# A change to a kernel

A Trainium2 kernel in raw Bass. Each change is traced through the code before it is run; then its result is given, and at the end why.

## The inputs

From the reference program:

~~~python
kernel_name = 'mk_gnn_preln_d4_gnn_r64_7e463f'
~~~

The reference program's inputs, by name, type and shape:

~~~text
x: float32 [100000, 64]
src: int32 [25000]
dst: int32 [25000]
edge_attr_16: float32 [25000, 16]
edge_attr_32: float32 [25000, 32]
edge_weight: float32 [25000]
L0_gnn_W_msg1: float32 [80, 16]
L0_gnn_b_msg1: float32 [16]
L0_gnn_W_skip1: float32 [64, 16]
L0_gnn_b_skip1: float32 [16]
L0_gnn_W_msg2: float32 [32, 16]
L0_gnn_b_msg2: float32 [16]
L0_gnn_W_skip2: float32 [16, 16]
L0_gnn_b_skip2: float32 [16]
L0_gnn_W_lin3: float32 [16, 64]
L0_gnn_b_lin3: float32 [64]
L1_gnn_W1: float32 [64, 160]
L1_gnn_b1: float32 [64]
L1_gnn_W2: float32 [64, 64]
L1_gnn_b2: float32 [64]
L1_gnn_w_ih: float32 [192, 64]
L1_gnn_w_hh: float32 [192, 64]
L1_gnn_b_ih: float32 [192]
L1_gnn_b_hh: float32 [192]
L2_gnn_W: float32 [11, 64, 64]
L2_gnn_bias: float32 [64]
L3_gnn_t: float32 [1]
~~~

## The kernel

This version passes the check below. Parts that the changes do not touch are left out, as marked.

~~~python
from contextlib import ExitStack, nullcontext
from math import comb, factorial
import concourse.bass as bass
from concourse import mybir
F32 = mybir.dt.float32
I32 = mybir.dt.int32
U32 = mybir.dt.uint32
ALU = mybir.AluOpType
ACT = mybir.ActivationFunctionType
AX = mybir.AxisListType
P = 128
N, D, E = 100000, 64, 25000
TILES = -(-E // P)
EP = TILES * P
PAD = (1 << 17) - 1
DIGITS = [(0, 6), (6, 6), (12, 5)]
GROUP = 7
GROUPS = TILES // GROUP
NO_ROW = 1 << 20
assert N < PAD and GROUPS * GROUP == TILES and GROUPS % 2 == 0
BANK = 512
NP, NC = 125, 16
CHUNKS = N // (NP * NC)
assert CHUNKS % 2 == 0 and CHUNKS * NP * NC == N
class Stage:
# ... lines 26 to 29 left out
    def sb(self, name, shape, dt=F32):
        return self.ctx.enter_context(self.nc.sbuf_tensor(f"{self.name}_{name}", shape, dt))
# ... lines 32 to 36 left out
    def sem(self, name):
        self.sems.append(self.nc.alloc_semaphore(f"{self.name}_{name}"))
        return self.sems[-1]
# ... lines 40 to 46 left out
        eng.wait_ge(sem, value)
        if not isinstance(value, int):
            eng.sem_inc(self.passed, 1)
class Chain:
    def __init__(self, stage, eng, sem):
        self.stage, self.eng, self.sem, self.n, self.base = stage, eng, sem, 0, 0
    def link(self, ins):
        self.n += 1
        ins.then_inc(self.sem, 1)
        self.stage.gate(self.eng, self.sem, self.base + self.n)
def halves(eng, count, body):
    body(0, True, False)
    with eng.Fori(1, count - 1) as i:
        body(i, False, False)
    body(count - 1, False, True)
def identity(st, eng, tile, sem):
    eng.memset(tile[:, :], 0.0).then_inc(sem, 1)
    eng.wait_ge(sem, 1)
    eng.affine_select(out=tile[:, :], in_=tile[:, :], compare_op=ALU.not_equal, fill=1.0, base=0,
                      pattern=[[-1, P]], channel_multiplier=1).then_inc(sem, 1)
def zero_pieces(*tables):
    pieces = []
    for z in tables:
        flat = z.rearrange("n w -> (n w)")
        size, at = flat.shape[0], 0
        while at < size:
            part = min(size - at, P * 4096)
            lanes = P if part % P == 0 else 125
            assert part % lanes == 0
            pieces.append((flat[at:at + part].rearrange("(p n) -> p n", p=lanes), lanes, part // lanes))
            at += part
    return pieces
def scatter_rows(nc, index, rows, width, table, bound):
    def attach(st):
        slot_i = [st.sb(f"move_i{h}", [P, GROUP], U32) for h in (0, 1)]
        slot_r = [st.sb(f"move_r{h}", [P, GROUP, width]) for h in (0, 1)]
        filled, sent = st.sem("move_filled"), [st.sem(f"move_sent{h}") for h in (0, 1)]
        def run(pool):
            def body(i, first, last):
                for h in (0, 1):
                    if not first:
                        st.gate(pool, sent[h], i * (16 * GROUP))
                    g = (2 * i + h) * GROUP
                    pool.tensor_copy(slot_i[h][:, :], index[:, bass.ds(g, GROUP)])
                    pool.tensor_copy(slot_r[h][:, :, :], rows[:, bass.ds(g, GROUP), :]).then_inc(filled, 1)
                    st.gate(pool, filled, 2 * i + h + 1)
                    for j in range(GROUP):
                        pool.indirect_dma_start(
                            table, bass.IndirectOffsetOnAxis(ap=slot_i[h][:, j:j + 1], axis=0),
                            slot_r[h][:, j, :], None, bounds_check=bound, oob_is_err=False).then_inc(sent[h], 16)
            halves(pool, GROUPS // 2, body)
            for h in (0, 1):
# ... lines 99 to 104 stand in the diff
        slot_r = [st.sb(f"move_r{h}", [P, GROUP, width]) for h in (0, 1)]
        filled, got = st.sem("move_filled"), [st.sem(f"move_got{h}") for h in (0, 1)]
        half = GROUPS // 2
        def run(pool):
            def take(i, h):
                st.gate(pool, got[h], (i + 1) * (16 * GROUP))
                pool.tensor_copy(found[:, bass.ds((2 * i + h) * GROUP, GROUP), :], slot_r[h][:, :, :])
            def body(i, first, last):
                for h in (0, 1):
                    if not first:
                        take(i - 1, h)
                    pool.tensor_copy(slot_i[h][:, :], index[:, bass.ds((2 * i + h) * GROUP, GROUP)]).then_inc(filled, 1)
                    st.gate(pool, filled, 2 * i + h + 1)
                    for j in range(GROUP):
                        pool.indirect_dma_start(slot_r[h][:, j, :], None, table,
                                                bass.IndirectOffsetOnAxis(ap=slot_i[h][:, j:j + 1], axis=0)).then_inc(got[h], 16)
            halves(pool, half, body)
            for h in (0, 1):
                take(half - 1, h)
        return run
    return attach
class NextEdge:
    def __init__(self, st, nc):
        self.nc = nc
        self.up, self.wrap = st.sb("shift_up", [P, P]), st.sb("shift_wrap", [P, P])
        self.moved, self.wrapped = st.ps("next_moved", [P, TILES]), st.ps("next_wrapped", [P, TILES])
        self.const, self.done = st.sem("shift_consts"), st.sem("next_done")
    def pool(self, pool):
        for tile in (self.up, self.wrap):
            pool.memset(tile[:, :], 0.0).then_inc(self.const, 1)
        pool.wait_ge(self.const, 2)
        for tile, base in ((self.up, -1), (self.wrap, P - 1)):
            pool.affine_select(out=tile[:, :], in_=tile[:, :], compare_op=ALU.not_equal, fill=1.0, base=base,
                               pattern=[[-1, P]], channel_multiplier=1).then_inc(self.const, 1)
    def tensor(self, pe, value):
        pe.wait_ge(self.const, 4)
        self.nc.tensor.matmul(self.moved[:, :], self.up[:, :], value, start=True, stop=True)
        self.nc.tensor.matmul(self.wrapped[:, :], self.wrap[:, :], value, start=True, stop=True).then_inc(self.done, 1)
    def vector(self, ch, out):
        ch.eng.wait_ge(self.done, 1)
        ch.link(self.nc.vector.tensor_copy(out[:, :], self.moved[:, :]))
        ch.link(self.nc.vector.tensor_tensor(out[:, 0:TILES - 1], out[:, 0:TILES - 1], self.wrapped[:, 1:], ALU.add))
SRC, DST, WGT, EA16, EA32, REC = 0, 1, 2, 3, 19, 52
NARROW = 4
class Sort:
    def __init__(self, nc, name, width, key, ping, pong, inputs):
        self.nc, self.name, self.width, self.key, self.inputs = nc, name, width, key, inputs
        self.ctx = ExitStack()
        self.rec = self.ctx.enter_context(nc.sbuf_tensor(f"{name}_records", [P, TILES, width], F32))
# ... lines 154 to 159 stand in the diff
        shift, bits = DIGITS[n]
        bins_n = 1 << bits
        st = Stage(nc, f"{self.name}_ranks{n}")
        onehot = st.sb("onehot", [P, bins_n, TILES])
        count = st.sb("count", [P, bins_n, TILES])
        bins = st.sb("bins", [P, bins_n])
        digit_i = st.sb("digit_i", [P, TILES], I32)
        digit, rank = st.sb("digit", [P, TILES]), st.sb("rank", [P, TILES])
        inbin, base, upto = (st.sb(x, [P, bins_n]) for x in ("inbin", "base", "upto"))
        below, ones = st.sb("below", [P, P]), st.sb("ones", [P, P])
        zero = st.sb("zero", [P, 4096])
        sums = st.ps("sums", [P, 2 * bins_n])
        loaded, blank, consts, step, counted, summed, zeroed, cleared = (
            st.sem(x) for x in ("loaded", "blank", "consts", "step", "counted", "summed", "zeroed", "cleared"))
        rec_key = rec[:, :, key].bitcast(I32)
        full, rest = E // TILES, E % TILES
        wide = self.width == REC
        if n == 0:
            src, dst, weight, ea16, ea32 = self.inputs
            column = st.sb("column", [P, 3, TILES])
        block = st.block()
        @block.sync
        def _(sync):
# ... lines 183 to 189 stand in the diff
                sync.dma_start(to[full:full + 1, 0:rest], a[full * TILES:E].rearrange("(p t) -> p t", p=1)).then_inc(loaded, 16)
            if wide:
                for a, to in ((ea16, rec[:, :, EA16:EA16 + 16]), (ea32, rec[:, :, EA32:EA32 + 32])):
                    sync.dma_start(to[0:full, :, :], a[0:full * TILES, :].rearrange("(p t) w -> p t w", p=full)).then_inc(loaded, 16)
                    sync.dma_start(to[full:full + 1, 0:rest, :], a[full * TILES:E, :].rearrange("(p t) w -> p t w", p=1)).then_inc(loaded, 16)
        n_loads = 1 if n else 10 if wide else 6
        @block.scalar
# ... lines 197 to 209 stand in the diff
                      allow_small_or_imprecise_dtypes=True).then_inc(consts, 1)
            pool.memset(ones[:, :], 1.0).then_inc(consts, 1)
            pool.memset(below[:, :], 1.0).then_inc(consts, 1)
            pool.wait_ge(consts, 3)
            pool.affine_select(out=below[:, :], in_=below[:, :], compare_op=ALU.is_gt, fill=0.0, base=0,
                               pattern=[[1, P]], channel_multiplier=-1).then_inc(consts, 1)
            if zeroes:
                pool.memset(zero[:, :], 0.0).then_inc(zeroed, 1)
        @block.tensor
        def _(pe):
            pe.wait_ge(consts, 4)
            pe.wait_ge(counted, 1)
            nc.tensor.matmul(sums[:, 0:bins_n], below[:, :], inbin[:, :], start=True, stop=True)
            nc.tensor.matmul(sums[:, bins_n:], ones[:, :], inbin[:, :], start=True, stop=True).then_inc(summed, 1)
        @block.vector
        def _(dve):
            link = Chain(st, dve, step).link
            dve.wait_ge(consts, 4)
# ... lines 228 to 234 stand in the diff
                                         ALU.logical_shift_right, ALU.bitwise_and))
            link(nc.vector.tensor_copy(digit[:, :], digit_i[:, :]))
            link(nc.vector.tensor_tensor(onehot[:, :, :], digit[:, None, :].to_broadcast([P, bins_n, TILES]),
                                         bins[:, :, None].to_broadcast([P, bins_n, TILES]), ALU.is_equal))
            flat1 = onehot[:, :, :].rearrange("p b t -> p (b t)")
            flat2 = count[:, :, :].rearrange("p b t -> p (b t)")
            link(nc.vector.tensor_tensor_scan(flat2, flat1, flat1, 0.0, ALU.add, ALU.max))
            link(nc.vector.tensor_copy(upto[:, :], count[:, :, TILES - 1]))
            nc.vector.tensor_copy(inbin[:, 0:1], upto[:, 0:1])
            nc.vector.tensor_tensor(inbin[:, 1:], upto[:, 1:], upto[:, 0:bins_n - 1], ALU.subtract).then_inc(counted, 1)
            dve.wait_ge(summed, 1)
            link(nc.vector.tensor_tensor_scan(base[:, :], sums[:, bins_n:], bins[:, :], 0.0, ALU.add, ALU.bypass))
            link(nc.vector.tensor_tensor(base[:, :], base[:, :], sums[:, bins_n:], ALU.subtract))
            link(nc.vector.tensor_tensor(base[:, :], base[:, :], sums[:, 0:bins_n], ALU.add))
            link(nc.vector.tensor_tensor(base[:, 1:], base[:, 1:], upto[:, 0:bins_n - 1], ALU.subtract))
            link(nc.vector.tensor_tensor(count[:, :, :], count[:, :, :],
                                         base[:, :, None].to_broadcast([P, bins_n, TILES]), ALU.add))
            link(nc.vector.tensor_tensor(count[:, :, :], count[:, :, :], onehot[:, :, :], ALU.mult))
            link(nc.vector.tensor_reduce(rank[:, :], count[:, :, :].rearrange("p b t -> p t b"), AX.X, ALU.add))
            link(nc.vector.tensor_scalar(rank_i[:, :], rank[:, :], -1.0, None, ALU.add))
        st.close()
    def close(self):
        self.ctx.close()
def broadcast(vector, partitions):
    return vector.rearrange("(a n) -> a n", a=1).to_broadcast([partitions, vector.shape[0]])
def by_chunk(table):
    return table[0:N, :].rearrange("(p c j) w -> p c j w", p=NP, c=CHUNKS)
class Norm:
    def __init__(self, st, nc):
        self.st, self.nc = st, nc
        self.total = [st.sb(f"ln_total{h}", [NP, NC]) for h in (0, 1)]
        self.var = [st.sb(f"ln_var{h}", [NP, NC]) for h in (0, 1)]
        self.centred = [st.sb(f"ln_centred{h}", [NP, NC, D]) for h in (0, 1)]
        self.square = [st.sb(f"ln_square{h}", [NP, NC, D]) for h in (0, 1)]
        self.eps = st.sb("ln_eps", [NP, 1])
        self.is_centred, self.is_squared, self.is_var, self.is_std = (
            st.sem(f"ln_{x}") for x in ("centred", "squared", "var", "std"))
    def centre(self, ch, h, x):
        nc = self.nc
        ch.link(nc.vector.tensor_reduce(self.total[h][:, :], x, AX.X, ALU.add))
        ch.link(nc.vector.tensor_scalar(self.total[h][:, :], self.total[h][:, :], -1.0 / D, None, ALU.mult))
        return nc.vector.tensor_tensor(self.centred[h][:, :, :], x, per_node(self.total[h]), ALU.add).then_inc(self.is_centred, 1)
    def square_up(self, act, i, h):
        self.st.gate(act, self.is_centred, 2 * i + h + 1)
        self.nc.scalar.activation(self.square[h][:, :, :], self.centred[h][:, :, :], ACT.Square).then_inc(self.is_squared, 1)
    def variance(self, ch, i, h):
        self.st.gate(ch.eng, self.is_squared, 2 * i + h + 1)
        self.nc.vector.tensor_reduce(self.var[h][:, :], self.square[h][:, :, :], AX.X, ALU.add).then_inc(self.is_var, 1)
    def root(self, act, i, h):
        self.st.gate(act, self.is_var, 2 * i + h + 1)
        self.nc.scalar.activation(self.var[h][:, :], self.var[h][:, :], ACT.Sqrt, bias=self.eps[:, :],
                                  scale=1.0 / D).then_inc(self.is_std, 1)
# ... lines 287 to 326 left out
def node_stage(nc, name, part, beside, ins, outs, units, at_once, cols, weights, biases, setup):
    first_chunk, chunks = part
    st = Stage(nc, f"{name}_{first_chunk}")
    steps = units // at_once
    parts = [(k, n, table, w) for k, (tables, w) in ins.items() for n, table in enumerate(tables)]
# ... lines 332 to 341 left out
    loaded = [st.sem(f"loaded{h}") for h in (0, 1)]
    stored = {k: [st.sem(f"stored_{k}{h}") for h in (0, 1)] for k in outs}
    ready, moved, copied, done, used = (
        st.sem(x) for x in ("source_ready", "transposed", "copied", "multiplied", "product_used"))
    def arrived(eng, i, h):
        st.gate(eng, loaded[h], (i + 1) * (16 * len(parts)))
# ... lines 348 to 373 left out
    def _(sync):
# ... lines 375 to 381 left out
        def load(i, h):
# ... lines 383 to 387 left out
            for k, n, table, w in parts:
                sync.dma_start(tin[k][h][:, :, n * w:(n + 1) * w], by_chunk(table)[:, bass.ds(chunk + first_chunk, 1), :, :]
                               .rearrange("p c j w -> p (c j) w")).then_inc(loaded[h], 16)
        slots(sync, chunks, [(0, load)])
    @block.scalar
    def _(act):
# ... lines 394 to 406 left out
        def store(k):
            def f(i, h):
                st.gate(act, hook["written"][k][0], 2 * i + h + 1)
                act.dma_start(by_chunk(outs[k][0])[:, bass.ds(2 * i + h + first_chunk, 1), :, :].rearrange("p c j w -> p (c j) w"),
# ... lines 411 to 459 left out
def projection_stage(nc, name, part, beside, ins, p_table, q_table, w_msg, w_skip, b_skip, per_unit, normed):
    width = P // per_unit
    def setup(st, tin, tout, bias, arrived, writable, product, used, ready):
        hid = [st.sb(f"hidden{h}", [NP, NC, width]) for h in (0, 1)]
# ... lines 464 to 497 left out
    weights = [(k * width, k * 32 + c, a) for k in range(per_unit) for c, a in ((0, w_msg), (16, w_skip))]
# ... lines 499 to 504 left out
        before = [st.sb(f"before{h}", [NP, NC, D]) for h in (0, 1)]
# ... lines 506 to 532 left out
def order_stage(nc, name, table, key, other, meta, degree=None):
    st = Stage(nc, name)
# ... lines 535 to 541 left out
    loaded, zeroed, keyed, step, made, written = (
        st.sem(n) for n in ("loaded", "zeroed", "keyed", "step", "made", "written"))
    if degree is not None:
        words_a, key_a = st.sb("words_a", [P, TILES, NARROW]), st.sb("key_a", [P, TILES])
        after, deg, start, before = st.sb("after", [P, TILES]), st.sb("deg", [P, TILES]), st.sb("start", [P, 1]), st.sb("before", [1, P + 1])
# ... lines 547 to 551 left out
    rows = table[0:EP, :].rearrange("(t p) w -> p t w", p=P)
# ... lines 553 to 565 left out
    def _(sync):
        with nc.allow_non_contiguous_dma("a few words of each record"):
            sync.dma_start(words[:, :, :], rows[:, :, 0:NARROW]).then_inc(loaded, 16)
            if degree is not None:
                sync.dma_start(words_a[:, :, :], table[0:EP, 0:NARROW].rearrange("(p t) w -> p t w", p=P)).then_inc(loaded, 16)
# ... lines 571 to 590 left out
    def _(dve):
        ch = Chain(st, dve, step)
        dve.wait_ge(loaded, 16 if degree is None else 32)
# ... lines 594 to 629 left out
def by_group(table, g, lo, hi, group=GROUP):
    return table[bass.ds(g * (group * P), group * P), lo:hi].rearrange("(j p) w -> p j w", p=P)
def edge_features_stage(nc, by_dst, w_e1, w_e2, b1, b2, eaw1, eaw2, ea32t):
    st = Stage(nc, "edge_features")
# ... lines 634 to 645 left out
        st.sem(n) for n in ("zeroed", "const", "loaded_w", "packed", "turned", "copied", "multiplied", "added"))
    loaded, stored16, stored32 = ([st.sem(f"{n}{h}") for h in (0, 1)] for n in ("loaded", "stored16_", "stored32_"))
# ... lines 648 to 656 left out
    def _(sync):
# ... lines 658 to 663 left out
        def load(i, h):
            unless_first(sync, i, turned, 2 * i + h - 1)
            sync.dma_start(attr[h][:, :, :], by_group(by_dst, 2 * i + h, EA16, EA16 + 48)).then_inc(loaded[h], 16)
        slots(sync, GROUPS, [(0, load)])
    @block.tensor
    def _(pe):
# ... lines 670 to 684 left out
        slots(pe, GROUPS, [(0, turn), (1, multiply)])
    @block.scalar
    def _(act):
        def copy(i, h):
# ... lines 689 to 695 left out
            act.dma_start(ea32t[:, bass.ds(g * (GROUP * P), GROUP * P)], t32[h][:, :]).then_inc(stored32[h], 16)
# ... lines 697 to 701 left out
        slots(act, GROUPS, [(0, copy), (2, store)])
        for h in (0, 1):
            act.wait_ge(stored32[h], 16 * (GROUPS // 2))
            act.wait_ge(stored16[h], 32 * (GROUPS // 2))
    @block.vector
    def _(dve):
        dve.wait_ge(loaded_w, 16 * (2 * GROUP + 2))
        def pack(i, h):
            st.gate(dve, loaded[h], (i + 1) * 16)
# ... lines 711 to 720 left out
        slots(dve, GROUPS, [(0, pack), (2, add_bias)])
    st.close()
def edge_stage(nc, name, meta, gathers, gathered, width, setup, scatter=None, add=False):
    st = Stage(nc, name)
# ... lines 725 to 727 left out
    index = [st.sb(f"index{h}", [P, len(gathers), GROUP], U32) for h in (0, 1)]
    to = [st.sb(f"to{h}", [P, GROUP], U32) for h in (0, 1)]
    keyslot = [st.sb(f"keyslot{h}", [P, GROUP]) for h in (0, 1)]
    rows = [st.sb(f"rows{h}", [P, GROUP, gathered]) for h in (0, 1)]
    values = [st.sb(f"values{h}", [P, GROUP, width]) for h in (0, 1)]
    same = [st.sb(f"same{h}", [P, GROUP, P]) for h in (0, 1)]
    carry = [st.sb(f"carry{h}", [P, GROUP, P]) for h in (0, 1)]
    sums = [st.sb(f"sums{h}", [P, GROUP, width]) for h in (0, 1)]
# ... lines 736 to 738 left out
        st.sem(n) for n in ("const", "loaded_meta", "index_ready", "to_ready", "key_turned", "same_made",
                            "values_ready", "summed", "sum_copied", "posted", "cleared"))
    got = [st.sem(f"gathered{h}") for h in (0, 1)]
    put = [st.sem(f"scattered{h}") for h in (0, 1)]
    half = GROUPS // 2
    per = 16 * GROUP
    hook = setup(st, dict(m=m, rows=rows, values=values, sums=sums, got=got, values_ready=values_ready,
# ... lines 746 to 758 left out
    def _(pool):
# ... lines 760 to 763 left out
        def gather(i, h, first):
# ... lines 765 to 768 left out
            for n, (table, _, at, wd) in enumerate(gathers):
                for j in range(GROUP):
                    pool.indirect_dma_start(rows[h][:, j, at:at + wd], None, table,
                                            bass.IndirectOffsetOnAxis(ap=index[h][:, n, j:j + 1], axis=0)).then_inc(got[h], 16)
        def send(i, h):
# ... lines 774 to 779 left out
            for j in range(GROUP):
                at = bass.IndirectOffsetOnAxis(ap=to[h][:, j:j + 1], axis=0)
                if add:
                    pool.indirect_dma_start(scatter, at, hook["sent"][h][:, j, :], None, compute_op=ALU.add).then_inc(put[h], 16)
                else:
                    pool.indirect_dma_start(scatter, at, sums[h][:, j, :], None, bounds_check=N - 1,
                                            oob_is_err=False).then_inc(put[h], 16)
# ... lines 787 to 799 left out
    def _(pe):
# ... lines 801 to 812 left out
        def sum_up(i, h, first):
            g = 2 * i + h
            st.gate(pe, values_ready, g + 1)
            for j in range(GROUP):
# ... lines 817 to 820 left out
                nc.tensor.matmul(psum[b][:, 0:width], same[h][:, j, :], values[h][:, j, :], start=True, stop=False)
# ... lines 822 to 824 left out
                nc.tensor.matmul(psum[b][:, 0:width], carry[h][:, j, :], before, start=False, stop=True).then_inc(summed, 1)
# ... lines 826 to 844 left out
    def _(act):
        if "act_start" in hook:
            hook["act_start"](act)
        def body(i, first, last):
            for h in (0, 1):
# ... lines 850 to 863 left out
                for j in range(GROUP):
                    st.gate(act, summed, g * GROUP + j + 1)
                    nc.scalar.activation(sums[h][:, j, :], psum[(h * GROUP + j) % 2][:, 0:width], ACT.Copy).then_inc(copied, 1)
# ... lines 867 to 870 left out
    def _(dve):
# ... lines 872 to 874 left out
        def stage(i, h, first):
# ... lines 876 to 879 left out
            for n, (_, row, _, _) in enumerate(gathers):
                nc.vector.tensor_copy(index[h][:, n, :], mi[:, row, bass.ds(g * GROUP, GROUP)])
            nc.vector.tensor_copy(keyslot[h][:, :], m[:, KEY, bass.ds(g * GROUP, GROUP)]).then_inc(idx_ready, 1)
        def stage_to(i, h, first):
            if not first:
                st.gate(dve, put[h], i * per)
            nc.vector.tensor_copy(to[h][:, :], mi[:, LAST, bass.ds((2 * i + h) * GROUP, GROUP)]).then_inc(to_ready, 1)
        def compare(i, h, first):
# ... lines 888 to 892 left out
            for row, mat in ((KEY, same), (PREV, carry)):
                ins = nc.vector.tensor_tensor(mat[h][:, :, :], turned,
                                              m[:, row, bass.ds(g * GROUP, GROUP)].unsqueeze(2).to_broadcast([P, GROUP, P]),
# ... lines 896 to 920 left out
def conv_edges(nc, name, meta, p_table, eaw, agg):
    def setup(st, c):
# ... lines 923 to 928 left out
        def values(dve, i, h, first):
            st.gate(dve, c["got"][h], (i + 1) * c["per"])
            st.gate(dve, arrived[h], (i + 1) * 16)
            return nc.vector.tensor_tensor(c["values"][h][:, :, :], c["rows"][h][:, :, :], feat[h][:, :, :], ALU.add)
        return {"sync": sync, "values": values}
    edge_stage(nc, name, meta, [(p_table, OTHER, 0, 16)], 16, 16, setup, scatter=agg)
def message_edges(nc, meta, h_table, ea32t, w1t, b1, w2t, b2, agg):
    def setup(st, c):
# ... lines 937 to 953 left out
        def sync(eng, i, h, first):
            if not first:
                st.gate(eng, hidden, 2 * i - 1 + h)
            eng.dma_start(attr[h][:, :], ea32t[:, bass.ds((2 * i + h) * (GROUP * P), GROUP * P)]).then_inc(arrived[h], 16)
        def pe(eng, i, h, first):
# ... lines 959 to 962 left out
            for j in range(GROUP):
                ins = nc.tensor.transpose(pt[:, j * P:(j + 1) * P], c["rows"][h][:, j, :], c["ident"][:, :])
# ... lines 965 to 997 left out
def gru_stage(nc, part, beside, x1, h1, agg, w_iht, w_hht, b_ih, b_hh, x2, h2):
    def setup(st, tin, tout, bias, arrived, writable, product, used, ready):
# ... lines 1000 to 1002 left out
        rest = [st.sb(f"rest{h}", [NP, NC, D]) for h in (0, 1)]
# ... lines 1004 to 1012 left out
        def vector(ch):
# ... lines 1014 to 1029 left out
            def mix(i, h):
# ... lines 1031 to 1034 left out
                ch.link(nc.vector.tensor_tensor(new[h][:, :, :], new[h][:, :, :], rest[h][:, :, :], ALU.mult))
# ... lines 1036 to 1043 left out
        def scalar(act, copies):
            def open_gates(i, h):
# ... lines 1046 to 1048 left out
                nc.scalar.activation(rest[h][:, :, :], gates[h][:, :, D:2 * D], ACT.Sigmoid, scale=-1.0).then_inc(flipped, 1)
# ... lines 1050 to 1061 left out
def cheb_weights_stage(nc, w, taylor):
    st = Stage(nc, "cheb_weights")
    terms = w.shape[0]
    wk, v = st.sb("w", [D, terms, D]), st.sb("v", [D, terms, D])
    loaded, step, stored = st.sem("loaded"), st.sem("step"), st.sem("stored")
    block = st.block()
    @block.sync
    def _(sync):
        sync.dma_start(wk[:, :, :], w.rearrange("k i o -> i k o")).then_inc(loaded, 16)
# ... lines 1071 to 1074 left out
    def _(dve):
        ch = Chain(st, dve, step)
        dve.wait_ge(loaded, 16)
# ... lines 1078 to 1086 left out
def cheb_stage(nc, x2, h2, agg, info, w0, bias_, h3, out):
    def setup(st, tin, tout, bias, arrived, writable, product, used, ready):
# ... lines 1089 to 1097 left out
        def pool(ch):
            def prepare(i, h):
# ... lines 1100 to 1103 left out
                rates = rate[:, bass.ds((2 * i + h) * NC, NC)].unsqueeze(2).to_broadcast([NP, NC, D])
# ... lines 1105 to 1151 left out
LIST = 8
BODY = 2 * GROUP * P
BODIES = EP // BODY
FEW = 2
FINE = 2 * FEW * P
FINES = EP // FINE
NEST = 7
assert FINES % NEST == 0 and FINES * FINE == EP
ZERO_ROW = EP
# ... lines 1161 to 1170 left out
def link_stage(nc, name, source, info, bodies_in, meta, next_list, bodies_out):
    st = Stage(nc, name)
# ... lines 1173 to 1175 left out
        st.sb(n, [P, TILES]) for n in ("next", "dst", "same", "low", "last", "pos", "flag", "tmp", "rank"))
# ... lines 1177 to 1179 left out
    rec = st.sb("records", [P, TILES, LIST])
    blank = st.sb("blank", [P, TILES, LIST])
# ... lines 1182 to 1191 left out
    loaded, const, step, cleared, flagged, ranked, rooted, made, stored, keyed = (
        st.sem(n) for n in ("loaded", "const", "step", "cleared", "flagged", "ranked",
                            "rooted", "made", "stored", "keyed"))
    block = st.block()
    n_loads = 2
    given_rec = st.sb("given_records", [P, TILES, LIST])
    following = NextEdge(st, nc)
    def load(sync):
        rows = source[0:EP, :].rearrange("(t p) w -> p t w", p=P)
        sync.dma_start(given_rec[:, :, :], rows).then_inc(loaded, 16)
        sync.dma_start(given[:, :], bodies_in).then_inc(loaded, 16)
    def fill_and_store(sync):
        sync.dma_start(info.rearrange("(p n) w -> p n w", p=NP), blank_info[:, :, :]).then_inc(cleared, 16)
        if next_list is not None:
            sync.dma_start(next_list.rearrange("(t p) w -> p t w", p=P), blank[:, :, :]).then_inc(cleared, 16)
# ... lines 1207 to 1219 left out
    def _(pool):
# ... lines 1221 to 1224 left out
        pool.memset(blank[:, :, :], 0.0).then_inc(const, 1)
# ... lines 1226 to 1237 left out
        pool.memset(blank[:, :, 0:2], float(PAD)).then_inc(rooted, 1)
        pool.memset(blank[:, :, 4:5], float(ZERO_ROW)).then_inc(rooted, 1)
# ... lines 1240 to 1242 left out
        pool.wait_ge(loaded, 16 * n_loads)
        bodies = pool.value_load(given[0:1, 0:1], min_val=1, max_val=BODIES)
        pool.wait_ge(cleared, 16 if next_list is None else 32)
        for n in range(passes):
            def move(i):
                c = i + bodies * n
                for h in (0, 1):
                    st.gate(pool, staged[h], c + 1)
                    for j in range(GROUP):
                        at = bass.IndirectOffsetOnAxis(ap=slot_i[h][:, j:j + 1], axis=0)
                        if n == 0:
                            pool.indirect_dma_start(info, at, slot_2[h][:, j, :], None, bounds_check=N - 1,
                                                    oob_is_err=False).then_inc(moves[h], 16)
                        elif n == 1:
                            pool.indirect_dma_start(slot_2[h][:, j, :], None, info, at).then_inc(moves[h], 16)
                        else:
                            pool.indirect_dma_start(next_list, at, slot_r[h][:, j, :], None, bounds_check=EP - 1,
                                                    oob_is_err=False).then_inc(moves[h], 16)
# ... lines 1261 to 1274 left out
    def _(dve):
        ch = Chain(st, dve, step)
        link, v = ch.link, nc.vector
        dve.wait_ge(loaded, 16 * n_loads)
# ... lines 1279 to 1281 left out
        for to, w in ((dst[:, :], 1), (m[:, WEIGHT, :], 2), (m[:, WEIGHT2, :], 3), (pointer[:, :], 4)):
# ... lines 1283 to 1304 left out
        def send(index, rows, slots, n):
            def body(i):
                c = i + bodies * n
                for h in (0, 1):
# ... lines 1309 to 1314 left out
                    ins = v.tensor_copy(slot_i[h][:, :], index[:, bass.ds(g, GROUP)])
                    if rows is not None:
                        ins = v.tensor_copy(slots[h][:, :, :], rows[:, bass.ds(g, GROUP), :])
                    ins.then_inc(staged[h], 1)
                if rows is None:
                    for h in (0, 1):
                        st.gate(dve, moves[h], (c + 1) * (16 * GROUP))
                        ins = v.tensor_copy(found[:, bass.ds((2 * i + h) * GROUP, GROUP), :], slot_2[h][:, :, :])
# ... lines 1323 to 1335 left out
        if next_list is not None:
            link(v.tensor_copy(rec[:, :, 3], m[:, WEIGHT2, :]))
# ... lines 1338 to 1340 left out
        link(v.memset(rec[:, :, 5:LIST], 0.0))
        for w, a in ((0, m[:, KEY, :]), (1, dst[:, :]), (2, m[:, WEIGHT, :]), (4, found[:, :, 0])):
            link(v.tensor_copy(rec[:, :, w], a))
# ... lines 1344 to 1356 left out
        send(at_rank, rec, slot_r, 2)
    st.close()
class FirstLink:
    def __init__(self, nc, source, degree, info, meta, next_list, bodies_out):
# ... lines 1361 to 1364 left out
        self.m, self.rec, self.low = sb("meta", [P, META, TILES]), sb("records", [P, TILES, LIST]), sb("low", [P, TILES])
# ... lines 1366 to 1371 left out
    def list_up(self):
        return scatter_rows(self.nc, self.at_rank, self.rec, LIST, self.next_list, EP - 1)
    def begin(self):
        nc, m, low = self.nc, self.m, self.low
        st = Stage(nc, "link1_begin")
        mi = m[:, :, :].bitcast(U32)
        tmp, last, pos, npos, deg = (st.sb(n, [P, TILES]) for n in ("tmp", "last", "pos", "npos", "deg"))
        blank, blank_info = st.sb("blank", [P, TILES, LIST]), st.sb("blank_info", [NP, N // NP, 2])
        loaded, const, filled, step, cleared = (st.sem(n) for n in ("loaded", "const", "filled", "step", "cleared"))
        block = st.block()
        @block.sync
        def _(sync):
            sync.dma_start(m[:, :, :], self.source).then_inc(loaded, 16)
            with nc.allow_non_contiguous_dma("one word of each record"):
                sync.dma_start(deg[:, :], self.degree.rearrange("(t p) -> p t", p=P)).then_inc(loaded, 16)
            sync.wait_ge(filled, 3)
            sync.dma_start(self.info.rearrange("(p n) w -> p n w", p=NP), blank_info[:, :, :]).then_inc(cleared, 16)
            sync.dma_start(self.next_list.rearrange("(t p) w -> p t w", p=P), blank[:, :, :]).then_inc(cleared, 16)
            sync.wait_ge(cleared, 32)
        @block.gpsimd
        def _(pool):
            pool.iota(pos[:, :], pattern=[[P, TILES]], base=0, channel_multiplier=1,
                      allow_small_or_imprecise_dtypes=True).then_inc(const, 1)
            pool.memset(blank[:, :, :], 0.0).then_inc(const, 1)
            pool.memset(blank_info[:, :, :], 0.0).then_inc(const, 1)
            pool.wait_ge(const, 3)
            pool.memset(blank[:, :, 0:2], float(PAD)).then_inc(filled, 1)
            pool.memset(blank[:, :, 4:5], float(ZERO_ROW)).then_inc(filled, 1)
            pool.memset(blank_info[:, :, 0:1], float(ZERO_ROW)).then_inc(filled, 1)
        @block.vector
        def _(dve):
            link, v = Chain(st, dve, step).link, nc.vector
            dve.wait_ge(loaded, 32)
# ... lines 1405 to 1421 left out
    def middle(self):
        nc, m, found, rec = self.nc, self.m, self.found, self.rec
        st = Stage(nc, "link1_middle")
# ... lines 1425 to 1461 left out
        def _(dve):
# ... lines 1463 to 1472 left out
            link(v.tensor_tensor(rec[:, :, 3], m[:, WEIGHT2, :], m[:, WEIGHT2, :], ALU.mult))
            link(v.memset(rec[:, :, 5:LIST], 0.0))
            for w, a in ((0, m[:, KEY, :]), (1, self.at_dst[:, :]), (2, m[:, WEIGHT, :]), (4, found[:, :, 0])):
                link(v.tensor_copy(rec[:, :, w], a))
# ... lines 1477 to 1491 left out
def first_cheb_edges(nc, meta, h_table, taylor, sums_table, target):
    def setup(st, c):
        w1 = st.sb("taylor1", [D, D])
        turned = st.sb("sums_t", [D, GROUP * P])
        sent = [st.sb(f"sent{h}", [P, GROUP, D]) for h in (0, 1)]
# ... lines 1497 to 1524 left out
        def values(eng, i, h, first):
            st.gate(eng, c["got"][h], (i + 1) * c["per"])
            w = c["m"][:, WEIGHT2, bass.ds((2 * i + h) * GROUP, GROUP)].unsqueeze(2).to_broadcast([P, GROUP, D])
            return nc.vector.tensor_tensor(c["values"][h][:, :, :], c["rows"][h][:, :, :], w, ALU.mult)
        def post(eng, i, h, first):
# ... lines 1530 to 1532 left out
            return nc.vector.tensor_copy(sent[h][:, :, :], pr[h][:, 0:GROUP * D].rearrange("p (j w) -> p j w", w=D))
# ... lines 1534 to 1536 left out
        return {"sync_start": lambda eng: eng.dma_start(w1[:, :], taylor[D:2 * D, :]).then_inc(loaded_w, 16),
# ... lines 1538 to 1540 left out
                "values": values, "post": post, "sent": sent}
# ... lines 1542 to 1546 left out
def first_expm_edges(nc, meta, h_table, t, factors, terms_table, target):
    def setup(st, c):
        K1 = factors.shape[1]
        sent = [st.sb(f"sent{h}", [P, GROUP, D]) for h in (0, 1)]
# ... lines 1551 to 1559 left out
        def sync(eng, i, h, first):
            st.gate(eng, c["posted"], 2 * i + h + 1)
            eng.dma_start(by_group(terms_table, 2 * i + h, 0, D), sent[h][:, :, :]).then_inc(stored[h], 16)
        def values(eng, i, h, first):
            st.gate(eng, c["got"][h], (i + 1) * c["per"])
            w = c["m"][:, WEIGHT, bass.ds((2 * i + h) * GROUP, GROUP)].unsqueeze(2).to_broadcast([P, GROUP, D])
            return nc.vector.tensor_tensor(c["values"][h][:, :, :], c["rows"][h][:, :, :], w, ALU.mult)
        def post(eng, i, h, first):
# ... lines 1568 to 1571 left out
            return nc.vector.tensor_scalar(sent[h][:, :, :], c["sums"][h][:, :, :], coef[:, 1:2], None, ALU.mult)
# ... lines 1573 to 1575 left out
        return {"sync_start": sync_start, "vector_start": vector_start, "sync": sync, "sync_end": sync_end,
                "values": values, "post": post, "sent": sent}
    edge_stage(nc, "expm_first", meta, [(h_table, OTHER, 0, D)], D, D, setup, scatter=target, add=True)
def tier_stage(nc, name, meta, bodies_in, before, tables, level, pairs, target, group=GROUP, taylor=None, expm=None):
    st = Stage(nc, name)
# ... lines 1581 to 1585 left out
    index, keyslot, rows, values = two("index", [P, group], U32), two("keyslot", [P, group]), two("rows", [P, group, D]), two("values", [P, group, D])
# ... lines 1587 to 1592 left out
    (const, loaded, staged, key_turned, same_made, values_ready, summed, copied, stored, step, cleared, scaled,
     turned_s, tcopied, product, checked, tested, level_ready, placed, cstep) = (st.sem(n) for n in (
         "const", "loaded", "staged", "key_turned", "same_made", "values_ready", "summed", "sum_copied",
         "stored", "step", "cleared", "scaled", "sums_turned", "turned_copied", "product", "checked", "tested",
         "level_ready", "placed", "coef_step"))
    got, sent, put = ([st.sem(f"{n}{h}") for h in (0, 1)] for n in ("gathered", "sent", "put"))
    if taylor is not None:
# ... lines 1600 to 1603 left out
        n_loads = 3
    else:
# ... lines 1606 to 1609 left out
        n_loads = 5
# ... lines 1611 to 1614 left out
    def levels(eng, run):
        run(0, level, before, tables[0], OTHER)
# ... lines 1617 to 1621 left out
        with eng.Fori(0, 2 * pairs // at_once) as q:
            st.gate(eng, level_ready, at_once * q + 1)
            any_due = eng.value_load(flag[0:1, 0:1], min_val=0, max_val=1)
            with eng.If(any_due > 0):
                for k in range(at_once):
# ... lines 1627 to 1630 left out
                    with eng.If(due > 0) if k else nullcontext():
                        run(n, n + level, tables[k % 2], tables[1 - k % 2], OWN)
# ... lines 1633 to 1638 left out
    def count(eng):
        eng.wait_ge(loaded, 16 * n_loads)
# ... lines 1641 to 1646 left out
    def _(sync):
        sync.dma_start(m[:, :, 0:TILES], meta).then_inc(loaded, 16)
        sync.dma_start(given[:, :], bodies_in).then_inc(loaded, 16)
        if taylor is not None:
            sync.dma_start(v[:, :, :], taylor.rearrange("(k i) o -> i k o", i=D)).then_inc(loaded, 16)
        else:
            for n in (0, 1):
                sync.dma_start(fac[:, n * K1:(n + 1) * K1], broadcast(factors[n, :], P)).then_inc(loaded, 16)
            sync.dma_start(tt[:, :], broadcast(t, P)).then_inc(loaded, 16)
        bodies, over_list = count(sync)
        def run(n, k, source, into, row):
            def body(i):
                c = n * bodies + i
                for h in (0, 1):
                    if taylor is not None:
                        st.gate(sync, copied, c * (2 * group) + (h + 1) * group)
                    else:
                        st.gate(sync, scaled, c * 2 + (h + 1))
                    sync.dma_start(by_group(into, 2 * i + h, 0, D, group), kept[h][:, :, :]).then_inc(stored, 16)
            over_list(body)
        levels(sync, run)
        st.gate(sync, stored, bodies * 32)
    @block.gpsimd
    def _(pool):
# ... lines 1671 to 1675 left out
        def run(n, k, source, into, row):
            def body(i):
                c = n * bodies + i
                st.gate(pool, staged, c + 1)
                for h in (0, 1):
                    for j in range(group):
                        pool.indirect_dma_start(rows[h][:, j, :], None, source,
                                                bass.IndirectOffsetOnAxis(ap=index[h][:, j:j + 1], axis=0)).then_inc(got[h], 16)
            over_list(body)
        levels(pool, run)
        def add(i):
            for h in (0, 1):
                st.gate(pool, sent[h], i + 1)
                for j in range(group):
                    pool.indirect_dma_start(target, bass.IndirectOffsetOnAxis(ap=index[h][:, j:j + 1], axis=0),
                                            rows[h][:, j, :], None, compute_op=ALU.add).then_inc(put[h], 16)
# ... lines 1692 to 1695 left out
    def _(pe):
# ... lines 1697 to 1699 left out
        def run(n, k, source, into, row):
            def body(i):
                c = n * bodies + i
                st.gate(pe, staged, c + 1)
                for h in (0, 1):
                    if h:
                        st.gate(pe, same_made, c * 2 + 1)
                    for j in range(group):
                        ins = nc.tensor.transpose(pkey[:, j * P:(j + 1) * P], keyslot[h][:, j:j + 1].to_broadcast([P, P]), ident[:, :])
                    ins.then_inc(key_turned, 1)
                for h in (0, 1):
                    st.gate(pe, values_ready, c * 2 + h + 1)
                    for j in range(group):
                        tile = h * group + j
                        if tile >= 2:
                            st.gate(pe, copied, c * (2 * group) + (tile - 1))
                        nc.tensor.matmul(psum[tile % 2][:, 0:D], same[h][:, j, :], values[h][:, j, :], start=True, stop=False)
                        if tile:
                            st.gate(pe, copied, c * (2 * group) + tile)
                        prior = sums[h][:, j - 1, :] if j else sums[1 - h][:, group - 1, :]
                        nc.tensor.matmul(psum[tile % 2][:, 0:D], carry[h][:, j, :], prior, start=False, stop=True).then_inc(summed, 1)
                if taylor is None:
                    return
                for h in (0, 1):
                    st.gate(pe, copied, c * (2 * group) + (h + 1) * group)
                    if h:
                        st.gate(pe, tcopied, c * 2 + 1)
                    for j in range(group):
                        ins = nc.tensor.transpose(pt[0:D, j * P:(j + 1) * P], sums[h][:, j, :], ident[:, :])
                    ins.then_inc(turned_s, 1)
                    st.gate(pe, tcopied, c * 2 + h + 1)
                    if h:
                        st.gate(pe, placed, c * 2 + 1)
                    for j in range(group):
                        ins = nc.tensor.matmul(pr[:, j * D:(j + 1) * D], turned[:, j * P:(j + 1) * P],
                                               v[:, bass.ds(k, 1), :].rearrange("i k o -> i (k o)"), start=True, stop=True)
                    ins.then_inc(product, 1)
            over_list(body)
            st.gate(pe, checked, n + 1)
            nc.tensor.matmul(pr[:, 0:1], ones[:, :], some[:, :], start=True, stop=True).then_inc(tested, 1)
        levels(pe, run)
    @block.scalar
    def _(act):
        act.wait_ge(cleared, 3)
        bodies, over_list = count(act)
        def run(n, k, source, into, row):
            def body(i):
                c = n * bodies + i
                for h in (0, 1):
                    for j in range(group):
                        st.gate(act, summed, c * (2 * group) + (h * group + j + 1))
                        nc.scalar.activation(sums[h][:, j, :], psum[(h * group + j) % 2][:, 0:D], ACT.Copy).then_inc(copied, 1)
                if taylor is None:
                    return
                for h in (0, 1):
                    st.gate(act, turned_s, c * 2 + h + 1)
                    if h:
                        st.gate(act, product, c * 2 + 1)
                    nc.scalar.activation(turned[:, :], pt[0:D, 0:group * P], ACT.Copy).then_inc(tcopied, 1)
            over_list(body)
        levels(act, run)
    @block.vector
    def _(dve):
# ... lines 1763 to 1769 left out
        def run(n, k, source, into, row):
# ... lines 1771 to 1773 left out
            def stage(i):
                for h in (0, 1):
                    g = (2 * i + h) * group
                    vx.tensor_copy(index[h][:, :], mi[:, row, bass.ds(g, group)])
                    ins = vx.tensor_copy(keyslot[h][:, :], m[:, KEY, bass.ds(g, group)])
                ins.then_inc(staged, 1)
            def body(i):
                c = n * bodies + i
                for h in (0, 1):
                    st.gate(dve, key_turned, c * 2 + h + 1)
                    turned_k = pkey[:, 0:group * P].rearrange("p (j e) -> p j e", e=P)
                    for r, mat in ((KEY, same), (PREV, carry)):
                        ins = vx.tensor_tensor(mat[h][:, :, :], turned_k,
                                               m[:, r, bass.ds((2 * i + h) * group, group)].unsqueeze(2).to_broadcast([P, group, P]), ALU.is_equal)
                    ins.then_inc(same_made, 1)
                for h in (0, 1):
                    st.gate(dve, got[h], (c + 1) * per)
                    w = m[:, weight, bass.ds((2 * i + h) * group, group)].unsqueeze(2).to_broadcast([P, group, D])
                    vx.tensor_tensor(values[h][:, :, :], rows[h][:, :, :], w, ALU.mult).then_inc(values_ready, 1)
# ... lines 1793 to 1795 left out
                for h in (0, 1):
                    part = acc[:, bass.ds((2 * i + h) * group, group), :]
# ... lines 1798 to 1804 left out
                    else:
                        st.gate(dve, copied, c * (2 * group) + (h + 1) * group)
                        vx.tensor_scalar(kept[h][:, :, :], sums[h][:, :, :], coef[:, bass.ds(k, 1)], None, ALU.mult).then_inc(scaled, 1)
# ... lines 1808 to 1810 left out
                        else:
                            vx.scalar_tensor_tensor(out=part, in0=kept[h][:, :, :], scalar=fac[:, bass.ds(k + K1, 1)], in1=part,
# ... lines 1813 to 1829 left out
        levels(dve, run)
        def give(i):
            for h in (0, 1):
# ... lines 1833 to 1835 left out
                vx.tensor_copy(index[h][:, :], mi[:, LAST, bass.ds(g, group)])
                vx.tensor_copy(rows[h][:, :, :], acc[:, bass.ds(g, group), :]).then_inc(sent[h], 1)
        over_list(give)
    st.close()
def gnn(nc, x, src, dst, ea16, ea32, ew, w, factors, out):
# ... lines 1841 to 1843 left out
    by_dst, half_d = dram("by_dst", [EP, REC]), dram("half_d", [EP, REC])
    by_src, half_s = dram("by_src", [EP, NARROW]), dram("half_s", [EP, NARROW])
    p1, q1, p2, q2, agg1, agg2 = (dram(n, [N, 16]) for n in ("p1", "q1", "p2", "q2", "agg1", "agg2"))
    eaw1, eaw2, ea32t = dram("eaw1", [EP, 16]), dram("eaw2", [EP, 16]), dram("ea32t", [32, EP])
# ... lines 1848 to 1850 left out
    aggc = dram("aggc", [N + EP, D])
    degree, info1 = dram("degree", [EP]), dram("info1", [N, 2])
    infos = [info1] + [dram(f"info{n}", [N, 2]) for n in (2, 3, 4)]
    metas = [dram(f"meta{n}", [P, META, TILES]) for n in (1, 2, 3, 4)]
    lists = [None] + [dram(f"list{n}", [EP, LIST]) for n in (2, 3, 4)]
    counts = [None] + [nc.dram_tensor(f"bodies{n}", [1, 2], I32, kind="Internal").ap() for n in (2, 3, 4)]
    level_sums = [dram(f"sums{n}", [EP + P, D]) for n in (1, 2, 3)]
    turns = [dram(f"turn{n}", [EP + P, D]) for n in (0, 1)]
    zeroes = zero_pieces(agg1, agg2, agg3, aggc, out[N:, :], level_sums[0][EP:, :], *level_sums[1:], *turns)
    share = -(-len(zeroes) // (2 * len(DIGITS)))
    inputs = (src, dst, ew, ea16, ea32)
    sort = Sort(nc, "sort_dst", REC, DST, by_dst, half_d, inputs)
# ... lines 1863 to 1907 left out
def kernel(**inputs):
# ... lines 1909 to 1911 left out
    from concourse.bass_utils import run_bass_kernel_spmd as run
# ... lines 1913 to 1929 left out
    out = nc.dram_tensor("out_nodes", (N + EP, D), mb.dt.float32, kind="ExternalOutput").ap()
    gnn(nc, *[aps[n] for n in INS], {n: aps[n] for n in WS}, fac, out)
    r = run(nc, [arrays], core_ids=[0])
    return r.results[0]["out_nodes"][0:N]
~~~

## The check

Each version is built for the chip and then run in the instruction-level simulator with its race detector on. The run must end, and the outputs must be finite and agree with the reference within bounds. A version can fail by a data race, a semaphore race, a deadlock, NaN or inf, wrong values, a read of memory that it has not written, or a refusal by the build. The simulator fills memory that was never written with NaN and refuses most reads of bytes that still belong to an earlier tile.

## Change 1, to the kernel above

~~~diff
--- before.py
+++ after.py
@@ -99,6 +99,18 @@
                 pool.wait_ge(sent[h], 16 * GROUP * (GROUPS // 2))
         return run
     return attach
+def scatter_wide_rows(nc, index, rows, table, bound):
+    def attach(st):
+        sent = st.sem("move_sent")
+        def run(pool):
+            for t in range(TILES):
+                if t >= 2 * GROUP:
+                    pool.wait_ge(sent, 16 * (t - 2 * GROUP + 1))
+                pool.indirect_dma_start(table, bass.IndirectOffsetOnAxis(ap=index[:, t:t + 1], axis=0),
+                                        rows[:, t, :], None, bounds_check=bound, oob_is_err=False).then_inc(sent, 16)
+            pool.wait_ge(sent, 16 * TILES)
+        return run
+    return attach
 def gather_rows(nc, index, found, width, table):
     def attach(st):
         slot_i = [st.sb(f"move_i{h}", [P, GROUP], U32) for h in (0, 1)]
@@ -154,6 +166,8 @@
         self.rank_i = self.ctx.enter_context(nc.sbuf_tensor(f"{name}_rank", [P, TILES], U32))
         self.tables = [ping if (len(DIGITS) - 1 - n) % 2 == 0 else pong for n in range(len(DIGITS))]
     def scatter(self, n):
+        if self.width == REC:
+            return scatter_wide_rows(self.nc, self.rank_i, self.rec, self.tables[n][:, :], EP - 1)
         return scatter_rows(self.nc, self.rank_i, self.rec, self.width, self.tables[n][:, :], EP - 1)
     def ranks(self, n, zeroes):
         nc, rec, rank_i, key = self.nc, self.rec, self.rank_i, self.key
@@ -183,7 +197,7 @@
             if n:
                 sync.dma_start(rec[:, :, :], self.tables[n - 1][0:EP, :].rearrange("(p t) w -> p t w", p=P)).then_inc(loaded, 16)
                 return
-            sync.wait_ge(blank, 3)
+            sync.wait_ge(blank, 4)
             for a, to in ((src.bitcast(F32), column[:, 0, :]), (dst.bitcast(F32), column[:, 1, :]),
                           (weight, column[:, 2, :])):
                 sync.dma_start(to[0:full, :], a[0:full * TILES].rearrange("(p t) -> p t", p=full)).then_inc(loaded, 16)
@@ -197,13 +211,18 @@
         def _(act):
             if zeroes:
                 act.wait_ge(zeroed, 1)
+                act.wait_ge(loaded, 16 * n_loads)
                 for to, lanes, words in zeroes:
                     act.dma_start(to, zero[0:lanes, 0:words]).then_inc(cleared, 16)
                 act.wait_ge(cleared, 16 * len(zeroes))
         @block.gpsimd
         def _(pool):
             if n == 0:
-                pool.memset(rec[:, :, :], 0.0).then_inc(blank, 1)
+                if wide:
+                    pool.memset(rec[:, rest:, :], 0.0).then_inc(blank, 1)
+                    pool.memset(rec[:, 0:rest, EA32 + 32:], 0.0).then_inc(blank, 1)
+                else:
+                    pool.memset(rec[:, :, :], 0.0).then_inc(blank, 2)
                 pool.memset(column[:, 0:2, rest:].bitcast(I32), PAD).then_inc(blank, 1)
                 pool.memset(column[:, 2, rest:], 0.0).then_inc(blank, 1)
             pool.iota(bins[:, :], pattern=[[1, bins_n]], base=0, channel_multiplier=0,
@@ -228,7 +247,7 @@
             dve.wait_ge(loaded, 16 * n_loads)
             if n == 0:
                 if not wide:
-                    dve.wait_ge(blank, 3)
+                    dve.wait_ge(blank, 4)
                 for at, c in ((SRC, 0), (DST, 1), (WGT, 2)):
                     link(nc.vector.tensor_copy(rec[:, :, at], column[:, c, :]))
             link(nc.vector.tensor_scalar(digit_i[:, :], rec_key, shift, (1 << bits) - 1,
~~~

### Trace

1. The diff, hunk by hunk.
 - New `scatter_wide_rows`: one semaphore `move_sent`, 196 unrolled indirect DMAs on Pool, sources `index[:, t:t + 1]` and `rows[:, t, :]` taken directly, no slots.
 - `Sort.scatter` uses it when `self.width == REC`.
 - `sync.wait_ge(blank, 4)` replaces 3.
 - Act gains `act.wait_ge(loaded, 16 * n_loads)` before the zeroing DMAs.
 - Pool's memset of `rec` is split in two for wide records; the narrow one increments `blank` by 2.
 - DVE's `blank` wait for narrow records becomes 4.

2. Constants. E = 25000 and P = 128 give TILES = 196 and EP = 25088. `full` = 25000 // 196 = 127 and `rest` = 25000 - 24892 = 108. GROUP = 7, GROUPS = 28. REC = 52, EA16 = 3, EA32 = 19.

3. Does the split memset leave any word of `rec` unwritten? `rec[:, rest:, :]` covers tiles 108 to 195 on every partition. `rec[:, 0:rest, EA32 + 32:]` covers word 51 of tiles 0 to 107. Words 0 to 2 of every tile come from the three `tensor_copy(rec[:, :, at], column[:, c, :])`. Words 3 to 18 and 19 to 50 come from `to[0:full, :, :]` (partitions 0 to 126, all tiles) and `to[full:full + 1, 0:rest, :]` (partition 127, tiles 0 to 107). Partition 127, tiles 108 to 195, is covered by the first memset. No hole is left, and the padding keeps its zeros.

4. Is the overlap of memset and loads ordered? Both touch tiles 108 to 195 on partitions 0 to 126. Sync waits `blank` at 4. Increments on the wide path: 1 + 1 + 1 (column indices) + 1 (column weight) = 4. On the narrow path: 2 + 1 + 1 = 4. Each wait asks for the whole total, so every memset has completed. DVE in the wide case waits `loaded` at 160, which follows sync's wait. That order holds.

5. Is `.then_inc(blank, 2)` on a compute instruction allowed? The overview page of the Trainium skill says compute semaphores increment by 1. It gives no builder message, and no printed builder code refuses 2. Since the waits ask for 4, the jump from 0 to 2 does no arithmetic harm. A refusal remains possible, but nothing printed establishes one.

6. Can the new wait on Act hang? It needs `loaded` at 16 * n_loads. For n = 0 wide the DMAs number 3 * 2 + 2 * 2 = 10, narrow 6, and for n > 0 a single one; `n_loads` is 10, 6, 1. For n = 0 sync issues them after `blank`, and Pool raises `blank` before anything that waits on another engine; for n > 0 sync issues its single load without that wait. Act contributes nothing to either, so there is no cycle. The zeroing DMAs still read `zero` after `zeroed`, and Act waits all of `cleared`. This place only moves work later.

7. Operands of the new scatter. `index` is `rank_i`, U32 [P, TILES], and one column is a [P, 1] offset list, as `slot_i[h][:, j:j + 1]` was. `rows[:, t, :]` is 52 contiguous words per partition. The table and `EP - 1` bound are unchanged. `rank_i` is written by the last DVE link in `ranks`, before `st.close()`. The body of `close` and the callers of `scatter` (lines 1863 to 1907) are left out, so the stage boundary cannot be read directly. The old scatter read the same two tensors on Pool from the same position, only through copies. The added exposure is that the DMAs read them until the end, and `pool.wait_ge(sent, 16 * TILES)` = 3136 holds Pool until all 196 are done. A later reload of `rec` therefore comes after every reader. Space shrinks, as two slots of 7 * 52 words go away.

8. Does the throttle have definite meaning? Run it by hand. For t = 0 to 13 there is no wait: 14 DMAs are issued, each adding 16 to `sent`, for a possible total of 224. At t = 14 the code runs `pool.wait_ge(sent, 16 * (t - 2 * GROUP + 1))` = `wait_ge(sent, 16)`. The DMA meant is t = 0, yet increments of all 14 are outstanding, and any of them, or parts of several, can bring the count to 16. At t = 100 the wait is for 16 * 87 = 1392, while 100 DMAs (1600) have been issued. At t = 195 it is for 16 * 182 = 2912 with 3120 issued. Only the last wait, 3136, asks for everything issued.

9. Does Pool's queue order make increment k belong to DMA k? The DMA page of the Trainium skill says no: a DMA runs over engines that finish independently, and when two in flight share a semaphore, a wait for 16·(k+1) can pass on the later DMA's increments. It asks for one semaphore per in-flight slot. Pool issues in order, but that is not completion order, so nothing closes the question here.

10. Compare the replaced pattern, checked by count rather than taken as proof. In `scatter_rows`, `st.gate(pool, sent[h], i * (16 * GROUP))` is reached with exactly i * 7 DMAs issued on `sent[h]`, since the other half uses its own semaphore. Every increment issued is needed, so only one set can meet the wait. At i = 1: 112 needed, 112 issued. The new code gives that up: 16 needed, 224 issued.

11. Does the ambiguity damage data? No slot is reused after the throttle; `rec` and `rank_i` stay fixed while rows go out, and ranks are distinct so destinations differ. Values would be right and the final wait complete. There is no data race or wrong value from it. What is left is the semaphore condition itself: a wait that different increments can meet, at t = 14 of the first wide scatter.

12. Weighing. The memset coverage, the `blank` totals and Act's extra wait all close. The increment by 2 is a small risk at build. The first real fault is `pool.wait_ge(sent, 16)` with 14 DMAs in flight on `sent`, present on every schedule because the issue code is fixed. The forecast is a semaphore race reported there. The remaining doubt is whether the detector treats DMAs of one Pool queue as completing in order, or ignores a wait that guards no data, in which case the version would pass.

Verdict before the run: it fails with a semaphore race (chance of passing: 35 in 100).

### Result

The version failed with a semaphore race.

~~~text
SemaphoreRace: Pool (I-218) waits for semaphore $121 project1_0_move_sent >= 16, which can be met by Pool (I-176) (incremented it to 16) and also by Pool (I-215) (incremented it to 224): on hardware the wait may pass after either.
~~~

## Trying a fix

Step 8 found this: I-218 is the wait for 16 at t = 14; I-176 and I-215 are the first and fourteenth DMAs, counting $121 `move_sent` to 16 and 224. A repair needs waits that cover everything issued on their semaphore.

~~~diff
--- before.py
+++ after.py
@@ -102,12 +102,15 @@
 def scatter_wide_rows(nc, index, rows, table, bound):
     def attach(st):
-        sent = st.sem("move_sent")
+        sent = [st.sem(f"move_sent{h}") for h in (0, 1)]
         def run(pool):
             for t in range(TILES):
-                if t >= 2 * GROUP:
-                    pool.wait_ge(sent, 16 * (t - 2 * GROUP + 1))
+                g, j = t // GROUP, t % GROUP
+                h = g % 2
+                if g >= 2 and j == 0:
+                    pool.wait_ge(sent[h], 16 * GROUP * (g // 2))
                 pool.indirect_dma_start(table, bass.IndirectOffsetOnAxis(ap=index[:, t:t + 1], axis=0),
-                                        rows[:, t, :], None, bounds_check=bound, oob_is_err=False).then_inc(sent, 16)
-            pool.wait_ge(sent, 16 * TILES)
+                                        rows[:, t, :], None, bounds_check=bound, oob_is_err=False).then_inc(sent[h], 16)
+            for h in (0, 1):
+                pool.wait_ge(sent[h], 16 * GROUP * (GROUPS // 2))
         return run
     return attach
~~~

At g = 2 the wait asks for 112 on `sent[0]`, where exactly seven DMAs have been issued; every later throttle likewise asks for all increments issued on its half, and the last waits ask for 1568 each. At most 14 DMAs remain in flight. The new semaphore is one more, still below the three of `scatter_rows`. A second fault in the memset or `blank` hunks could have been hidden, but their counts close. Chance of passing: 88 in 100.

The patched version passed the check.

The run confirms that the batch waits on two semaphores remove the race and that the other hunks pass with them, though none was tested alone; the patched version was not run on a chip. The patch cures the fault. It gives up the wait before each single tile: seven DMAs of one half must all land before that half is used again. The reads in place stay, and no other printed place shows the slip.

## Why change 1 failed

The rule, for equal DMA increments still in flight on one semaphore: an increment that a wait does not count is safe only when ordered after the wait or after the counted increments. The Trainium skill's DMA page gives the ground, since engines finish independently. Before the change, each gate of `scatter_rows` needed every increment issued.

On a chip the failing version would likely lose no data (not run): the throttle frees no buffer, and the last wait needs all 3136.

The trace in hindsight. Steps 8 to 10 decided it, and they hold. The result settles the doubt in step 12: the detector neither takes DMAs of one Pool queue as completing in order nor ignores a wait that guards no data. The doubt of step 5 about `.then_inc(blank, 2)` is settled for this check, since the patched version keeps it and passes. Step 7 left the stage boundary open because the callers are left out; the patched version has the same boundary.

To carry over. When a change replaces batch waits by a sliding window over DMAs on one semaphore, compare each wait's value with all the increments issued by then; if it asks for less than all, and the increments beyond its count are not ordered after those it counts, different DMAs can meet it, even where no buffer is reused.
